# A change to a kernel

A Trainium2 kernel in raw Bass. Each change is traced through the code before it is run; then its result is given, and at the end why.

## The inputs

From the reference program:

~~~python
kernel_name = 'mk_xattn_ffn_d4_seqx_r8_7de162'
~~~

The reference program's inputs, by name, type and shape:

~~~text
x: float32 [16, 64, 256]
ctx_2048: float32 [16, 64, 256]
L0_xattn_w: float32 [256]
L0_xattn_u: float32 [256]
L0_ffn_W_gate: float32 [16, 256]
L0_ffn_W_qkv: float32 [768, 256]
L1_xattn_wq: float32 [256, 256]
L1_xattn_bq: float32 [256]
L1_xattn_wkv: float32 [512, 256]
L1_xattn_bkv: float32 [512]
L1_xattn_wp: float32 [256, 256]
L1_xattn_bp: float32 [256]
L1_ffn_input2: float32 [256, 256]
L1_ffn_scale: float32 []
L1_ffn_scale1: float32 []
L2_ffn_w_gate_up: float32 [2048, 256]
L2_ffn_w_proj: float32 [256, 1024]
L3_ffn_gate_w: float32 [8, 256]
L3_ffn_w1: float32 [8, 896, 256]
L3_ffn_w2: float32 [8, 256, 896]
L3_ffn_w3: float32 [8, 896, 256]
~~~

## The kernel

This version passes the check below. Parts that the changes do not touch are left out, as marked.

~~~python
from contextlib import ExitStack
import concourse.bass as bass
from concourse import mybir
F32 = mybir.dt.float32
BF16 = mybir.dt.bfloat16
I32 = mybir.dt.int32
U32 = mybir.dt.uint32
ALU = mybir.AluOpType
ACT = mybir.ActivationFunctionType
AX = mybir.AxisListType
P = 128
B, T, D = 16, 64, 256
N = B * T
NT = N // P
KC = D // P
# ... lines 16 to 23 left out
TU = P // DH
# ... lines 25 to 40 left out
    def link(self, ins):
        self.n = self.n + 1
        ins.then_inc(self.sem, 1)
        self.eng.wait_ge(self.sem, self.n)
def program(nc, x, ctx_2048, ctx_channels, L0_xattn_w, L0_xattn_u, L0_ffn_W_gate, L0_ffn_W_qkv, L1_xattn_wq, L1_xattn_bq,
            L1_xattn_wkv, L1_xattn_bkv, L1_xattn_wp, L1_xattn_bp, L1_ffn_input2, L1_ffn_scale, L1_ffn_scale1,
            L2_ffn_w_gate_up, L2_ffn_w_proj, L3_ffn_gate_w, L3_ffn_experts, out):
    with ExitStack() as ctx:
# ... lines 49 to 58 left out
        X = sb("X", [P, NT * D])
        XN = sb("XN", [P, NT * D])
        ident = sb("ident", [P, P])
        identb = sb("identb", [P, P], BF16)
        stats = sb("stats", [P, NT * 6])
# ... lines 64 to 70 left out
        def carve(*shape, dt=F32, at=None):
# ... lines 72 to 75 left out
            if at is None:
                top[0] -= words
                at = top[0]
            assert at >= 0, "the shared region is full"
# ... lines 80 to 89 left out
        bank = [ctx.enter_context(nc.psum_tensor(f"bank{i}", [P, 1024], F32)) for i in range(4)]
        def ps(b, lo=0, hi=512):
            return bank[b // 2][:, 512 * (b % 2) + lo:512 * (b % 2) + hi]
        C = carve(NT * D)
        CT = carve(KC, N)
        XT = carve(KC, N)
# ... lines 96 to 99 left out
        wpT = carve(KC, D)
# ... lines 101 to 114 left out
        x_done = sem("residual_tiles_done")
# ... lines 116 to 154 left out
        s_att = Signals("attention_")
# ... lines 156 to 236 left out
        before = small(P // 2).bitcast(BF16)
# ... lines 238 to 247 left out
        xb = [wide[:, D * j:D * j + D] for j in range(2)]
        xbT = [wide[:, 2 * D + D * j:3 * D + D * j] for j in range(2)]
        yb = [wide[:, 4 * D + D * j:5 * D + D * j] for j in range(2)]
        silu8 = wide[:, 6 * D:6 * D + I8]
        HB8 = [wide[:, 6 * D + I8 * (j + 1):6 * D + I8 * (j + 2)] for j in range(2)]
        HT8 = [XN[:, I8 * j:I8 * j + I8] for j in range(2)]
        YG = region[:, 0:2 * NT * D].rearrange("p (k t d) -> p k t d", k=2, t=NT)
        lo_hot = wide[:, 0:NT * P].bitcast(BF16).rearrange("p (j l) -> p j l", l=P)
        hi_hot = small(2 * NT * 2 * SLOTS // 2).bitcast(BF16).rearrange("p (j v s) -> p j v s", v=2, s=SLOTS)
        lane_no, slot_no, tile_base = small(P), small(SLOTS), small(2 * NT)
        slot_of, lane_of, posk = small(2, NT), small(2, NT), small(2, NT)
        lane_1 = small(1)
        spare_row = small(SLOTS)
        source = small(SLOTS)
        spare = small(SLOTS)
        assert at8[0] <= 20 * D - KC * E8
        to_row = sb("to_row", [P, SLOTS], U32)
        from_row = sb("from_row", [P, SLOTS], U32)
        xn_dram = nc.dram_tensor("norm_rows", (N, D), F32, kind="Internal").ap()
        ys_dram = nc.dram_tensor("choice_results", (ROWS8, D), F32, kind="Internal").ap()
        s_moe = Signals("moe_")
        def tile_stats(e, s, i):
            e.wait_ge(x_done, NT * (s - 1) + i + 1)
            e.bn_stats(stats[:, 6 * i:6 * i + 6], X[:, D * i:D * i + D])
        def vec_norm(e, ch, s, first=0):
            if s and s != 5:
                e.wait_ge(x_done, NT * s)
            for i in range(first, NT):
                if s == 5:
                    e.wait_ge(x_done, NT * (s - 1) + i + 1)
                last = e.bn_stats(stats[:, 6 * i:6 * i + 6], X[:, D * i:D * i + D])
            ch.link(last)
            for i in range(NT):
                last = e.bn_aggr(meanvar[:, 2 * i:2 * i + 2], stats[:, 6 * i:6 * i + 6])
            ch.link(last)
            e.tensor_scalar(vareps[:, :], meanvar[:, 1:2 * NT:2], 1e-5, None, ALU.add).then_inc(s_var, NT)
            norm_tiles(e, s, 0, NT)
        def norm_tiles(e, s, lo, hi):
            e.wait_ge(s_rstd, NT * s + hi)
            for i in range(lo, hi):
# ... lines 288 to 296 stand in the diff
            e.tensor_scalar(vareps[:, lo:hi], meanvar[:, 2 * lo + 1:2 * hi:2], 1e-5, None, ALU.add).then_inc(s_var, hi - lo)
        def pool_norm(e, s, lo=0, hi=NT):
            e.wait_ge(s_var, NT * s + hi)
            e.tensor_tensor(rstd[:, lo:hi], vareps[:, lo:hi], half_neg[:, lo:hi], ALU.pow).then_inc(s_rstd, hi - lo)
        def quantise(e, ch, src, dst, sc):
            ch.link(e.tensor_reduce(sc[:, 0:1], src, AX.X, ALU.max, apply_absolute_value=True))
            ch.link(e.tensor_scalar(sc[:, 1:2], sc[:, 0:1], 1.0 / 127.0, 1e-8, ALU.mult, ALU.max))
            ch.link(e.reciprocal(sc[:, 2:3], sc[:, 1:2]))
            ch.link(e.tensor_scalar(dst, src, sc[:, 2:3], 127.0, ALU.mult, ALU.min))
            ch.link(e.tensor_scalar(dst, dst, -127.0, MAGIC, ALU.max, ALU.add))
            return e.tensor_scalar(dst, dst, MAGIC, sc[:, 1:2], ALU.subtract, ALU.mult)
        def quantise_in_psum(e, ch, src, dst, sc):
            ch.link(e.tensor_reduce(sc[:, 0:1], src, AX.XY, ALU.max, apply_absolute_value=True))
            ch.link(e.tensor_scalar(sc[:, 1:2], sc[:, 0:1], 1.0 / 127.0, 1e-8, ALU.mult, ALU.max))
            ch.link(e.reciprocal(sc[:, 2:3], sc[:, 1:2]))
            ch.link(e.tensor_scalar(src, src, sc[:, 2:3], 127.0, ALU.mult, ALU.min))
            ch.link(e.tensor_scalar(src, src, -127.0, MAGIC, ALU.max, ALU.add))
            return e.tensor_scalar(dst.rearrange("p (h d) -> p h d", d=HD), src, MAGIC, sc[:, 1:2], ALU.subtract, ALU.mult)
        def round_f8(e, ch, v, m, out_):
            ch.link(e.tensor_scalar(m.bitcast(U32), v.bitcast(U32), 0x7F800000, None, ALU.bitwise_and))
            ch.link(e.tensor_scalar(m, m, 2.0 ** -6, 1.5 * 2.0 ** 20, ALU.max, ALU.mult))
            ch.link(e.tensor_tensor(v, v, m, ALU.add))
            ch.link(e.tensor_tensor(v, v, m, ALU.subtract))
            ch.link(e.tensor_scalar(m, v, F8_PAST, 0.0, ALU.mult, ALU.mult))
            return e.tensor_tensor(out_, v, m, ALU.add)
        def split3(e, ch, src, rest, parts):
            ch.link(e.tensor_copy(parts[0], src))
            ch.link(e.tensor_tensor(rest, src, parts[0], ALU.subtract))
            ch.link(e.tensor_copy(parts[1], rest))
            ch.link(e.tensor_tensor(rest, rest, parts[1], ALU.subtract))
            return e.tensor_copy(parts[2], rest)
        def w_blocks():
            def flat(dst, raw, rows):
                blocks = [raw[:, r, P * c:P * c + P] for c in range(KC) for r in range(rows)]
                d = dst.rearrange("p a b -> p (a b)")
                return [(d[:, 512 * g:512 * g + 512], blocks[4 * g:4 * g + 4]) for g in range(len(blocks) // 4)]
            return flat(wqT, wq_raw, 2) + flat(wpT, wp_raw, 2)
        def pool_attention(e, ch, s):
            def kbd(i):
                if NT * s + i >= 2:
                    e.wait_ge(s_att["scores_made"], NT * s + i - 1)
                for c in range(1 if s == 0 else KC):
                    src = kTs if s == 0 else KT[:, c, P * i:P * i + P]
                    last = e.tensor_tensor(KBD[i % 2][c], src.unsqueeze(1).broadcast_to([P, HC, P]),
                                           headmask.unsqueeze(2).broadcast_to([P, HC, P]), ALU.mult)
                last.then_inc(s_att["key_blocks"], 1)
            if s == 0:
                for t in range(NT + 1):
                    if t >= 1:
                        e.wait_ge(s_att["key_T_ready"], t)
                        kbd(t - 1)
                    if t < NT:
                        e.wait_ge(s_att["kv_selected"], t + 1)
                        if t >= 1:
                            e.wait_ge(s_att["key_T_in_psum"], t)
                        e.tensor_copy(krep, SEL[:, t, 0:HD].unsqueeze(1).broadcast_to([P, HC, HD])).then_inc(s_att["key_repeated"], 1)
                    if t >= 1:
                        pool_context_part(e, ch, 0, t - 1)
            else:
                pool_norm(e, 2, 0, 4)
                e.wait_ge(s_att["k_ready"], 2 * KC)
                e.wait_ge(s_att["v_copied"], NT)
                e.wait_ge(s_att["norm_quantised"], 4)
                for i in range(NT):
                    kbd(i)
                    e.tensor_tensor(V[:, i, :], V[:, i, :], bvrow, ALU.add).then_inc(s_att["v_ready"], 1)
                    e.wait_ge(s_att["v_ready"], i + 1)
                    if i == 1:
                        pool_norm(e, 2, 4, NT)
                    pool_context_part(e, ch, 1, i - 1)
                    if i >= 2:
                        pool_blank_keys(e, ch, i - 2)
                for i in range(NT):
                    xi = X[:, D * i:D * i + D]
                    e.tensor_tensor(xi, xi, bprow, ALU.add).then_inc(s_att["bias_added"], 1)
        def pe_attention(e, s, token_to_channel, turn_half, project_half):
            e.wait_ge(s_wt, 2)
            e.wait_ge(s_loaded["wqkv"], 32)
# ... lines 375 to 383 stand in the diff
                turn_half(XN, hf, first)
            def queries(hf, first):
                e.wait_ge(s_turned, TURN["att1"] + KC * (hf + 1))
                project_half(wqT, 0, XT, hf, first, s_att["q_in_psum"])
            def key_value(i):
                if i >= 2:
                    e.wait_ge(s_att["kv_selected"], i - 1)
                    e.wait_ge(s_att["key_T_ready"], i - 1)
                if i >= 4:
                    e.wait_ge(s_att["out_normalised"], NT * s + i - 3)
                if i == 0:
                    e.wait_ge(s_turned, TURN["att0"] + KC)
                    e.wait_ge(x_done, NT)
                for c in range(KC):
                    e.matmul(ps(4 + i % 2, 288, 288 + H), XT[:, c, P * i:P * i + P], wgT[:, c, :],
                             start=(c == 0), stop=(c == KC - 1))
                for c in range(KC):
                    last = e.matmul(ps(6 + i % 2), XT[:, c, P * i:P * i + P], wqkvT[:, c, D:3 * D],
                                    start=(c == 0), stop=(c == KC - 1))
                last.then_inc(s_att["kv_made"], 1)
            def key_T(i):
                e.wait_ge(s_att["key_repeated"], i + 1)
                if i >= 4:
                    e.wait_ge(s_att["out_normalised"], NT * s + i - 3)
                e.transpose(ps(4 + i % 2, 320, 320 + P), krep.rearrange("p a b -> p (a b)"), ident[:, :]).then_inc(s_att["key_T_in_psum"], 1)
            def sbank(i):
                return bank[0 if s == 0 or i % 2 == 0 else 3]
            def scores(i):
                e.wait_ge(s_att["key_blocks"], NT * s + i + 1)
                if s == 0:
                    if i == 0:
                        e.wait_ge(s_att["q_ready"], 4)
                    if i >= 1:
                        e.wait_ge(s_att["scores_shifted"], NT * s + i)
                else:
                    if i == 0:
                        e.wait_ge(s_att["q_ready"], 6)
                        e.wait_ge(s_att["scores_shifted"], NT)
                    if i == 4:
# ... lines 423 to 436 left out
            def probs_T(i):
# ... lines 438 to 441 left out
                for j in range(8):
                    last = e.transpose(bank[1][:, P * j:P * j + P], PR[i % 2][:, P * j:P * j + P], ident[:, :])
# ... lines 444 to 457 left out
                        last = e.matmul(ps(4 + i % 2, w * j, w * j + w)[T * b:T * b + T, :],
                                        PT[:, P * j + T * b:P * j + T * b + T], VBD[i % 2][:, b, 0 if s == 0 else j, :],
                                        start=True, stop=True)
                last.then_inc(s_att["values_made"], 1)
            if s == 0:
                key_value(0)
                for hf in range(2):
                    e.wait_ge(s_turned, TURN["att0"] + KC * (hf + 1))
                    project_half(wqkvT, 0, XT, hf, KC * hf, s_att["q_in_psum"])
            L = 1 if s == 0 else 0
            for t in range(NT + 5):
                for f, lag in ((scores, 1 + L), (key_T, 1), (values, 3 + L), (probs_T, 2 + L)):
                    if s == 1 and t == 3 and f is values:
                        queries(1, 4)
                    if 0 <= t - lag < NT and not (s == 1 and f is key_T):
                        f(t - lag)
                if s == 0 and 1 <= t < NT:
                    key_value(t)
                if s == 0 and t == NT + 2:
                    e.wait_ge(s_att["kv_selected"], NT)
                    quantised_T(0, 6)
                if s == 0 and t == NT + 3:
                    queries(0, 6)
                if s == 1 and t == 2:
                    e.wait_ge(s_att["out_normalised"], NT)
                    quantised_T(1, 4)
                if s == 1 and t == NT:
                    e.wait_ge(s_att["out_quantised"], 4)
                    e.wait_ge(s_att["scores_shifted"], 2 * NT - 1)
                    turn_half(XN, 0, 0)
                if s == 1 and t in (NT + 1, NT + 2):
                    e.wait_ge(s_turned, TURN["att1out"] + KC)
                    for i in range(2):
                        out_project(2 * (t - NT - 1) + i)
            if s == 1:
                e.wait_ge(s_att["out_quantised"], NT)
                e.wait_ge(s_att["scores_shifted"], 2 * NT)
                turn_half(XN, 1, 6)
                e.wait_ge(s_turned, TURN["att1out"] + 2 * KC)
                e.wait_ge(s_att["probs_T_scalar"], 2 * NT)
# ... lines 498 to 503 stand in the diff
            def quantised_T(hf, first):
                leave_half(XT, hf, first, s_turn, s_turned, base=TURN["att1"])
            def queries(hf, first):
                leave_half(QT, hf, first, s_att["q_in_psum"], s_att["q_ready"], bqcol, base=4)
            def gate_sum(i):
                e.wait_ge(s_att["gates_read"], i + 1)
                if i >= 1:
                    e.wait_ge(s_att["kv_selected"], i)
                e.activation(gate[:, 4, :], gate[:, 3, :], ACT.Exp, bias=nmx[:, 0:1],
                             accum_out=gate[:, 5, 0:1]).then_inc(s_att["gate_sum_ready"], 1)
            def key_T(i):
                e.wait_ge(s_att["key_T_in_psum"], i + 1)
                if i >= 1:
                    e.wait_ge(s_att["key_blocks"], NT * s + i)
                e.activation(kTs, ps(4 + i % 2, 320, 320 + P), ACT.Copy).then_inc(s_att["key_T_ready"], 1)
            def probs(i):
                e.wait_ge(s_att["scores_shifted"], NT * s + i + 1)
                if i >= 2:
                    e.wait_ge(s_att["probs_turned_in_psum"], NT * s + i - 1)
                e.activation(PR[i % 2], SS[i % 2], ACT.Exp, scale=HD ** -0.5).then_inc(s_att["probs_ready"], 1)
            def value_blocks(i):
                if i == 0:
                    e.wait_ge(s_att["consts"], 4)
                    if s == 1:
                        e.wait_ge(s_att["values_made"], NT)
                if i >= 2:
                    e.wait_ge(s_att["values_made"], NT * s + i - 1)
                if s == 0:
                    e.wait_ge(s_att["kv_selected"], i + 1)
                else:
                    e.wait_ge(s_att["v_ready"], i + 1)
                for b in range(2):
                    for h2 in range(2):
                        if s == 0:
                            dst = VBD[i % 2][T * h2:T * h2 + T, b, 0, (HD + 1) * h2:(HD + 1) * h2 + HD]
                            src = SEL[T * b:T * b + T, i, HD:2 * HD]
                        else:
                            dst = VBD[i % 2][T * h2:T * h2 + T, b, :, (HD + 1) * h2:(HD + 1) * h2 + HD]
                            src = V[T * b:T * b + T, i, :].rearrange("p (j h d) -> p j h d", h=2, d=HD)[:, :, h2, :]
                        last = e.activation(dst, src, ACT.Copy)
                last.then_inc(s_att["value_blocks"], 1)
            def probs_T(i):
                e.wait_ge(s_att["probs_turned_in_psum"], NT * s + i + 1)
                if i >= 1:
                    e.wait_ge(s_att["values_made"], NT * s + i)
                e.activation(PT[:, 0:512], bank[1][:, 0:512], ACT.Copy).then_inc(s_att["probs_T_scalar"], 1)
            if s == 0:
                gate_sum(0)
                leave(QT, 0, s_att["q_in_psum"], s_att["q_ready"])
            L = 1 if s == 0 else 0
            for t in range(NT + 5):
                if s == 1 and t == 3:
                    queries(1, 4)
                for f, lag in ((key_T, 1), (value_blocks, 2 + L), (probs, 1 + L), (probs_T, 2 + L)):
                    if 0 <= t - lag < NT and not (s == 1 and f is key_T):
                        f(t - lag)
                if s == 0 and 1 <= t < NT:
                    gate_sum(t)
                if s == 0 and t == NT + 2:
                    quantised_T(0, 6)
                if s == 0 and t == NT + 3:
                    queries(0, 6)
                if s == 1 and t == 2:
                    quantised_T(1, 4)
                if s == 1 and t == NT:
                    leave_half(XT, 0, 0, s_turn, s_turned, base=TURN["att1out"])
                if s == 1 and t in (NT + 1, NT + 2):
                    e.wait_ge(s_chan["ctx_parts_stored"], 16 * 5 * NT)
# ... lines 572 to 577 stand in the diff
                e.wait_ge(s_xn, 2 * NT + hi)
                amax, scale, inv = (gate[:, j, lo:hi] for j in range(3))
                half = XN[:, D * lo:D * hi]
                ch.link(e.tensor_reduce(amax, half.rearrange("p (t d) -> p t d", d=D), AX.X, ALU.max,
                                        apply_absolute_value=True))
                ch.link(e.tensor_scalar(scale, amax, 1.0 / 127.0, 1e-8, ALU.mult, ALU.max))
                ch.link(e.reciprocal(inv, scale))
                for i in range(lo, hi):
                    xi = XN[:, D * i:D * i + D]
                    last = e.tensor_scalar(xi, xi, inv[:, i - lo:i - lo + 1], 127.0, ALU.mult, ALU.min)
                ch.link(last)
                ch.link(e.tensor_scalar(half, half, -127.0, MAGIC, ALU.max, ALU.add))
                for i in range(lo, hi):
                    xi = XN[:, D * i:D * i + D]
                    e.tensor_scalar(xi, xi, MAGIC, scale[:, i - lo:i - lo + 1], ALU.subtract, ALU.mult)\
                        .then_inc(s_att["norm_quantised"], 1)
            def select(i):
                lg = ps(4 + i % 2, 288, 288 + H)
                e.wait_ge(s_att["kv_made"], i + 1)
                if i == 0:
                    e.wait_ge(s_att["consts"], 4)
                if i >= 1:
                    e.wait_ge(s_att["gate_sum_ready"], i)
                ch.link(e.tensor_copy(gate[:, 3, :], lg))
                lg = gate[:, 3, :]
                e.tensor_reduce(nmx[:, 0:1], lg, AX.X, ALU.max, negate=True).then_inc(s_att["gates_read"], 1)
                e.wait_ge(s_att["gates_read"], i + 1)
                ch.link(e.tensor_scalar(gate[:, 0, :], lg, nmx[:, 0:1], 0.0, ALU.add, ALU.is_ge))
                ch.link(e.tensor_tensor(gate[:, 1, :], gate[:, 0, :], revh, ALU.mult))
                ch.link(e.tensor_reduce(gate[:, 5, 1:2], gate[:, 1, :], AX.X, ALU.max))
                ch.link(e.tensor_scalar(gate[:, 2, :], gate[:, 1, :], gate[:, 5, 1:2], None, ALU.is_equal))
                ind = gate[:, 2, :].unsqueeze(2).broadcast_to([P, H, HD])
                for sv in range(2):
                    last = e.tensor_tensor(tmp[:, D * sv:D * sv + D].rearrange("p (h d) -> p h d", d=HD),
                                           ps(6 + i % 2, D * sv, D * sv + D).rearrange("p (h d) -> p h d", d=HD),
                                           ind, ALU.mult)
                ch.link(last)
                e.wait_ge(s_att["gate_sum_ready"], i + 1)
                e.reciprocal(gate[:, 5, 2:3], gate[:, 5, 0:1])
                ch.link(e.tensor_reduce(SEL[:, i, :].rearrange("p (s d) -> p s d", d=HD),
                                        tmp.rearrange("p (s h d) -> p s d h", h=H, d=HD), AX.X, ALU.add))
                e.tensor_scalar(SEL[:, i, HD:2 * HD], SEL[:, i, HD:2 * HD], gate[:, 5, 2:3], None, ALU.mult).then_inc(s_att["kv_selected"], 1)
            def shift(i):
# ... lines 621 to 624 left out
                ch.link(e.tensor_reduce(gate[:, 6, :], src, AX.X, ALU.max))
# ... lines 626 to 634 left out
            def normalise(i):
                e.wait_ge(s_att["values_made"], NT * s + i + 1)
                o = ps(4 + i % 2, 0, H * (HD + 1)).rearrange("p (h d) -> p h d", d=HD + 1)
                ch.link(e.reciprocal(rec.unsqueeze(2), o[:, :, HD:HD + 1]))
                out_ = o[:, :, 0:HD]
                if s == 0:
                    dst = OA[:, i, :]
                    e.tensor_tensor(dst.rearrange("p (h d) -> p h d", d=HD), out_,
                                    rec.unsqueeze(2).broadcast_to([P, H, HD]), ALU.mult).then_inc(s_att["out_normalised"], 1)
                    e.wait_ge(s_att["out_normalised"], i + 1)
                    xi = X[:, D * i:D * i + D]
                    e.tensor_tensor(xi, xi, dst, ALU.add).then_inc(x_done, 1)
                    if i % 4:
                        tile_stats(e, 2, i - 1)
                else:
                    ch.link(e.tensor_tensor(out_, out_, rec.unsqueeze(2).broadcast_to([P, H, HD]), ALU.mult))
                    quantise_in_psum(e, ch, out_, XN[:, D * i:D * i + D], gate[:, 7, 0:4]).then_inc(s_att["out_quantised"], 1)
            L = 1 if s == 0 else 0
            for t in range(NT + 5):
                for f, lag in ((shift, 1 + L), (normalise, 3 + L), (probs_T, 2 + L)):
                    if 0 <= t - lag < NT:
                        f(t - lag)
                if s == 0 and t < NT:
                    select(t)
                if s == 0 and t == NT:
                    e.wait_ge(x_done, NT + 4)
                    norm_variance(e, ch, 2, 0, 4, first=3)
                if s == 0 and t == NT + 1:
                    quantise_norm(0, 4)
                if s == 0 and t == NT + 2:
                    vec_f8_weights(e, ch)
                if s == 0 and t == NT + 3:
                    e.wait_ge(x_done, 2 * NT)
                    norm_variance(e, ch, 2, 4, NT, first=NT - 1)
                if s == 1 and t == 1:
                    quantise_norm(4, NT)
        def vec_middle(e, ch):
            def stats_behind(s, i, lo):
                if i > lo:
                    tile_stats(e, s, i - 1)
# ... lines 675 to 688 stand in the diff
                    xi = X[:, D * i:D * i + D]
                    e.scalar_tensor_tensor(xi, ps(i // 2, D * (i % 2), D * (i % 2) + D), fsc[:, 4:5], xi,
                                           ALU.mult, ALU.add).then_inc(x_done, 1)
                    stats_behind(4, i, lo)
                variance(4, lo, hi)
            def round_half(hf):
                cols = slice(N * hf, N * hf + N)
                e.wait_ge(s_xn, 3 * NT + 4 * hf + 4)
# ... lines 697 to 706 stand in the diff
            split_q(e, ch, 0, qrest[0])
            round_half(1)
            split_q(e, ch, 1, qrest[0])
            add_f8(4, NT)
            norm_tiles(e, 4, 4, NT)
        def vec_f8_weights(e, ch):
            e.wait_ge(s_f8["weights_loaded"], 48)
            ch.link(e.reciprocal(fsc[:, 2:4], fsc[:, 0:2]))
            ch.link(e.tensor_tensor(fsc[:, 4:5], fsc[:, 2:3], fsc[:, 3:4], ALU.mult))
            w = q2_raw.rearrange("p a b -> p (a b)")
            ch.link(e.tensor_scalar(w, w, fsc[:, 1:2], None, ALU.mult))
            round_f8(e, ch, w, q2_tmp, q2.rearrange("p a b -> p (a b)")).then_inc(s_f8["weights_rounded"], 1)
        def pe_f8(e):
            for hf in range(2):
                e.wait_ge(s_f8["norm_rounded"], hf + 1)
                for c in range(KC):
                    for j in range(4):
                        i = 4 * hf + j
                        last = e.transpose(ps(4 + KC * hf + c).bitcast(BF16)[:, P * j:P * j + P],
                                           q1[:, D * i + P * c:D * i + P * c + P], identb[:, :])
                    last.then_inc(s_f8["turned_in_psum"], 1)
                e.wait_ge(s_f8["weights_rounded"], 1)
                e.wait_ge(s_f8["turned_ready"], KC * hf + KC)
                e.wait_ge(x_done, 2 * NT + 4 * hf + 4)
                for i in range(4 * hf, 4 * hf + 4):
                    for c in range(KC):
                        last = e.matmul(ps(i // 2, D * (i % 2), D * (i % 2) + D), q1T[:, c, P * i:P * i + P], q2[:, c, :],
                                        start=(c == 0), stop=(c == KC - 1))
                    last.then_inc(s_f8["projected"], 1)
        def act_f8(e):
            def turned_f8(hf):
                for c in range(KC):
                    g = KC * hf + c
# ... lines 740 to 745 stand in the diff
            act_blanks(e, QS[0:2], False)
            turned_f8(0)
            act_blanks(e, QS[2:4], True)
            for c in range(2):
                act_ternary_cast(e, c)
                act_ternary_load(e, c + 2)
            e.activation(VT1[:, :, :, DH:2 * DH], ident[:, 0:1].broadcast_to([P, KC * (UNITS + 1) * DH]).rearrange(
                "p (c u k) -> p c u k", c=KC, k=DH), ACT.Copy, bias=1.0, scale=0.0)
            e.activation(VT1[:, :, UNITS, 0:DH], ident[:, 0:KC * DH].rearrange("p (c k) -> p c k", c=KC), ACT.Copy,
                         bias=1.0, scale=0.0).then_inc(s_chan["value_columns"], 1)
            e.wait_ge(s_loaded["ctxT"], 16)
            e.activation(VT1[:, :, 0:UNITS, 0:DH], CT.rearrange("p c (u k) -> p c u k", k=DH), ACT.Copy)\
                .then_inc(s_chan["value_columns"], 1)
            turned_f8(1)
        ROWS = 9 * DH
        PAIRS = UNITS // 2
        TP5 = TU // 2
        QSCALE = DH ** -0.5
        def sp_parts(e, i, dram, parts, stored):
            for j in range(dram.shape[0]):
                e.dma_start(dram[j, :, TU * i:TU * i + TU, :].rearrange("k u d -> u k d"),
                            parts[j % 3][:, D * i:D * i + D]).then_inc(stored, 16)
        def sp_context_parts(e, i):
            e.wait_ge(s_chan["ctx_split"], 1 + 2 * i // NT)
            sp_parts(e, i, c_dram, cpart, s_chan["ctx_parts_stored"])
        def sp_first_keys(e):
            e.wait_ge(s_chan["fill_ready"], 1)
            e.wait_ge(s_chan["stack_blanks"], 1)
            for r in range(RING):
                e.dma_start(KS[r][ROWS:ROWS + 3, :, :], fill5[32:35, :].rearrange("p (u d) -> p u d", d=D))\
                    .then_inc(s_chan["key_ones"], 16)
            for i in range(RING):
                sp_stack_k(e, i)
        def sp_stack_k(e, i):
            if i >= RING:
                e.wait_ge(s_chan["scores_T_made"], TP5 * (i - RING + 1))
            for r in range(3):
                e.dma_start(KS[i % RING][3 * DH * r:3 * DH * (r + 1), :, :],
                            c_dram[r:r + 3, :, TU * i:TU * i + TU, :].rearrange("j k u d -> (j k) u d"))\
                    .then_inc(s_chan[f"stacked{i % RING}"], 16)
# ... lines 786 to 827 left out
        def values_in(e, i):
# ... lines 829 to 831 left out
            if i >= SETS:
                e.wait_ge(x_done, 4 * NT + i - SETS + 1)
            v = o_dram[i].rearrange("q (g r) d -> (q g) r d", g=4)
            for dst, lo in ((NUM5, 0), (DEN5, DH)):
                e.dma_start(dst[i % SETS], v[:, lo:lo + DH, :])\
# ... lines 837 to 857 left out
        def act_blanks(e, stacks, signal):
            for s in stacks:
                rows = s[64:P, :, :].rearrange("p u d -> p (u d)").bitcast(F32)
                last = e.activation(rows, ident[64:P, 0:1].broadcast_to([P - 64, STACK]), ACT.Copy, scale=0.0)
# ... lines 862 to 884 left out
        def pe_channel(e):
            e.wait_ge(x_done, 3 * NT + 4)
# ... lines 887 to 898 left out
            def maxima_T(w):
# ... lines 900 to 904 left out
                e.transpose(turned_maxima(i), nmax[i % 2], ident[:, :]).then_inc(s_chan["maxima_turned"], 1)
            def scores_T(w):
                i = w // TP5
                if w == 0:
                    e.wait_ge(x_done, 4 * NT)
# ... lines 910 to 936 left out
        def act_channel(e):
# ... lines 938 to 942 left out
            def values(w):
# ... lines 944 to 949 left out
                e.activation(OALL[i % 2][:, q % 4, :], ps(6, 0, D), ACT.Copy).then_inc(s_chan["values_copied"], 1)
# ... lines 951 to 974 left out
        def add_values(e, ch, i):
            e.wait_ge(s_chan["sums_inverted"], i + 1)
            ch.link(e.tensor_tensor(NUM5[i % SETS], NUM5[i % SETS], DEN5[i % SETS], ALU.mult))
            xi = X[:, D * i:D * i + D]
            e.tensor_tensor(xi, xi, NUM5[i % SETS], ALU.add).then_inc(x_done, 1)
        def vec_channel(e, ch):
# ... lines 981 to 984 left out
            def maxima(w):
                i = w // TP5
                for u in range(2):
# ... lines 988 to 991 left out
                    at_ = KC * (n % TU)
                    e.tensor_reduce(nmax[i % 2][:, at_:at_ + KC], score_bank("scores", n).rearrange("p (c n) -> p c n", c=KC),
                                    AX.X, ALU.max, negate=True).then_inc(s_chan["maxima_ready"], 1)
# ... lines 995 to 1006 left out
            def weights(w):
                for first, c in WEIGHTS.items():
                    if 0 <= w - first < 4:
                        vec_ternary_step(e, ch, c, w - first)
# ... lines 1011 to 1035 left out
        def act_ternary_cast(e, c):
            e.wait_ge(s_tern[f"weights_loaded{c % 2}"], 16 * (c // 2 + 1))
            if c == 0:
                e.wait_ge(x_done, 3 * NT)
            e.activation(tern[:, ternary_slices(c)[0]], traw[c % 2], ACT.Copy).then_inc(s_tern["weights_cast"], 1)
        def vec_ternary_step(e, ch, c, step):
            cols, g = ternary_slices(c)
            w = tern[:, cols]
            if step == 0:
                e.wait_ge(s_tern["weights_cast"], c + 1)
                if c == 0:
                    e.wait_ge(x_done, 4 * NT)
                ch.link(e.tensor_reduce(tscale[:, g], by_group(w), AX.X, ALU.add, apply_absolute_value=True))
# ... lines 1049 to 1073 left out
        def vec_ternary(e, ch):
# ... lines 1075 to 1093 left out
            def hidden_T(i):
                e.wait_ge(s_tern["hidden_turned"], i + 1)
                if i >= 2:
                    e.wait_ge(s_tern["projected"], i - 1)
                e.tensor_copy(HT6[i % 2][:, 512:1024], bank[2][:, 512:1024]).then_inc(s_tern["hidden_T_vector"], 1)
            def add(i):
                e.wait_ge(s_tern["projected"], i + 1)
                e.wait_ge(s_tern["rms_inverted"], i + 1)
                xi = X[:, D * i:D * i + D]
                e.scalar_tensor_tensor(xi, ps(6 + i % 2, 0, D), sinv[:, i:i + 1], xi, ALU.mult, ALU.add).then_inc(x_done, 1)
# ... lines 1104 to 1124 left out
        def act_ternary(e, ch, turned):
            for g, (dst, _) in enumerate(t6_blocks()):
                e.wait_ge(s_tern["weights_turned"], g + 1)
                e.activation(dst, ps(g % 4 + 4).bitcast(BF16), ACT.Copy).then_inc(s_tern["weights_T_ready"], 1)
# ... lines 1129 to 1140 left out
            def hidden_T(i):
                e.wait_ge(s_tern["hidden_turned"], i + 1)
                if i >= 2:
                    e.wait_ge(s_tern["projected"], i - 1)
                e.activation(HT6[i % 2][:, 0:512], bank[2][:, 0:512], ACT.Copy).then_inc(s_tern["hidden_T_scalar"], 1)
            tile_steps([(gate_silu, 0), (square, 0), (hidden_T, 1)])
        def pe_ternary(e, token_to_channel):
# ... lines 1148 to 1158 left out
            def gate_up(i):
                e.wait_ge(s_tern["norm_split"], i + 1)
                for hf in range(2):
# ... lines 1162 to 1165 left out
                    for j in range(3):
                        for c in range(KC):
                            for gu in range(2):
                                lo = H6 * gu + 512 * hf
                                last = e.matmul(bank[hf][:, 512 * gu:512 * gu + 512], x6[j][:, c, P * i:P * i + P],
                                                guT[:, c, lo:lo + 512], start=(j == 0 and c == 0), stop=(j == 2 and c == KC - 1))
                    last.then_inc(s_tern["gate_up_made"], 1)
            def hidden_T(i):
# ... lines 1174 to 1177 left out
                for k in range(H6 // P):
                    last = e.transpose(bank[2][:, P * k:P * k + P], H6B[i % 2][:, P * k:P * k + P], ident[:, :])
                last.then_inc(s_tern["hidden_turned"], 1)
            def project(i):
                e.wait_ge(s_tern["hidden_T_scalar"], i + 1)
                e.wait_ge(s_tern["hidden_T_vector"], i + 1)
                if i >= 2:
                    e.wait_ge(x_done, 5 * NT + i - 1)
# ... lines 1186 to 1188 left out
                last.then_inc(s_tern["projected"], 1)
            tile_steps([(gate_up, 0), (hidden_T, 1), (project, 2)])
        def pe_batch(e):
# ... lines 1192 to 1202 left out
            def values(i):
                e.wait_ge(s_batch["values_weighed"], i + 1)
                if i >= 2:
                    e.wait_ge(x_done, 6 * NT + i - 1)
# ... lines 1207 to 1222 left out
        def vec_batch(e, ch):
            vec_norm(e, ch, 6, NT - 1)
            def maxima(i):
# ... lines 1226 to 1228 left out
                ch.link(e.tensor_reduce(nmax7[:, i % 2, :], bank[i % 2][:, :].rearrange("p (j d) -> p j d", d=D), AX.X,
# ... lines 1230 to 1242 left out
            def add(i):
                e.wait_ge(s_batch["values_made"], i + 1)
                xi = X[:, D * i:D * i + D]
                e.tensor_tensor(xi, xi, ps(4 + i % 2, 0, D), ALU.add).then_inc(x_done, 1)
# ... lines 1247 to 1252 left out
        def sp_experts(e):
            e.wait_ge(x_done, 6 * NT)
            e.dma_start(gwT, L3_ffn_gate_w).then_inc(s_moe["router_loaded"], 16)
            for x8 in range(E8):
                if x8 == E8 - 2:
                    e.wait_ge(x_done, 7 * NT)
# ... lines 1259 to 1266 left out
        def slot_steps(e, fns):
            most = 4
            first = most + 2 + most % 2
            last = first + (SLOTS - first) // 2 * 2
# ... lines 1271 to 1274 left out
            for w in range(first):
                step(w, w % 2, True)
            with e.Fori(first, last, 2) as w:
# ... lines 1278 to 1316 left out
        def vec_experts(e, ch):
# ... lines 1318 to 1327 left out
            ch.link(e.tensor_reduce(v["mx"], r["lg"], AX.X, ALU.max))
            e.tensor_tensor(r["lg"], r["lg"], per_tile(v["mx"]), ALU.subtract).then_inc(s_moe["logits_shifted"], 1)
            e.wait_ge(s_moe["logits_exp"], 1)
            ch.link(e.tensor_reduce(v["z"], r["ex"], AX.X, ALU.add))
            ch.link(e.reciprocal(v["rz"], v["z"]))
            ch.link(e.tensor_tensor(r["pr"], r["ex"], per_tile(v["rz"]), ALU.mult))
            for src, m, o in (("pr", "m1", "o1"), ("p2", "m2", "o2")):
                ch.link(e.tensor_reduce(v[m], r[src], AX.X, ALU.max))
                ch.link(e.tensor_tensor(r["m"], r[src], per_tile(v[m]), ALU.is_equal))
                ch.link(e.tensor_tensor(r["key"], r["m"], per_expert(rev8), ALU.mult))
                ch.link(e.tensor_reduce(v["k"], r["key"], AX.X, ALU.max))
# ... lines 1339 to 1360 left out
            for k, o in enumerate(("o1", "o2")):
                ch.link(e.tensor_tensor(r["sel"], r["pos"], r[o], ALU.mult))
                ch.link(e.tensor_reduce(posk[:, k, :], r["sel"], AX.X, ALU.add))
# ... lines 1364 to 1377 left out
            ch.link(e.tensor_reduce(etf, cmp8, AX.X, ALU.add))
# ... lines 1379 to 1406 left out
            for i in range(NT):
                e.wait_ge(s_moe[f"results_in{i // 2}"], 32)
                xi = X[:, D * i:D * i + D]
                ch.link(e.scalar_tensor_tensor(xi, YG[:, 0, i, :], weight8[:, 0, i:i + 1], xi, ALU.mult, ALU.add))
                e.scalar_tensor_tensor(xi, YG[:, 1, i, :], weight8[:, 1, i:i + 1], xi, ALU.mult, ALU.add).then_inc(x_done, 1)
        def act_experts(e, turned):
# ... lines 1413 to 1420 left out
            def rows_T(s, par):
# ... lines 1422 to 1424 left out
                e.activation(xbT[par], ps(6, 0, D), ACT.Copy).then_inc(s_moe["rows_T_ready"], 1)
# ... lines 1426 to 1432 left out
            def hidden_T(s, par):
# ... lines 1434 to 1436 left out
                e.activation(HT8[par][:, 0:512], bank[2][:, 0:512], ACT.Copy).then_inc(s_moe["hidden_T_scalar"], 1)
# ... lines 1438 to 1440 left out
        def pe_experts(e, token_to_channel):
# ... lines 1442 to 1459 left out
            def rows_T(s, par):
# ... lines 1461 to 1463 left out
                for c in range(KC):
                    last = e.transpose(ps(6, P * c, P * c + P), xb[par][:, P * c:P * c + P], ident[:, :])
# ... lines 1466 to 1481 left out
            def hidden_T(s, par):
# ... lines 1483 to 1486 left out
                for k in range(I8 // P):
                    last = e.transpose(bank[2][:, P * k:P * k + P], HB8[par][:, P * k:P * k + P], ident[:, :])
# ... lines 1489 to 1508 left out
        def _(e):
            for hf in range(2):
                tiles_in(e, hf, X[:, :], x, f"x{hf}")
# ... lines 1512 to 1525 left out
            e.wait_ge(x_done, NT)
# ... lines 1527 to 1537 left out
            for i in range(NT):
                e.wait_ge(x_done, NT * (STAGES - 1) + i + 1)
                e.dma_start(out_tiles[i], X[:, D * i:D * i + D]).then_inc(s_out, 16)
            e.wait_ge(s_out, 16 * NT)
        @block.gpsimd
        def _(e):
            ch = Chain(e, s_pool)
            e.memset(half_neg[:, :], -0.5)
            ch.link(e.memset(ident[:, :], 0.0))
            ch.link(e.affine_select(out=ident[:, :], in_=ident[:, :], compare_op=ALU.not_equal, fill=1.0, base=0,
                                    pattern=[[-1, P]], channel_multiplier=1))
            e.tensor_copy(identb[:, :], ident[:, :]).then_inc(s_ident, 1)
# ... lines 1550 to 1591 left out
        def _(e):
            e.wait_ge(s_ident, 1)
            def turn_half(src, hf, first):
                for c in range(KC):
                    for j in range(4):
                        i = 4 * hf + j
                        last = e.transpose(ps(first + c, P * j, P * j + P), src[:, D * i + P * c:D * i + P * c + P],
                                           ident[:, :])
                    last.then_inc(s_turn, 1)
            def project_half(w, lo, src, hf, first, done):
                for f in range(KC):
                    for c in range(KC):
                        last = e.matmul(ps(first + f), w[:, c, lo + P * f:lo + P * f + P], src[:, c, 512 * hf:512 * hf + 512],
                                        start=(c == 0), stop=(c == KC - 1))
                    last.then_inc(done, 1)
            def token_to_channel(src, first, ready, base):
                for hf in range(2):
                    e.wait_ge(ready, base + 4 * (hf + 1))
                    turn_half(src, hf, first + KC * hf)
# ... lines 1611 to 1624 left out
            for g, (_, srcs) in enumerate(blocks):
# ... lines 1626 to 1628 left out
                at_ = 0
                for srcb in srcs:
                    n = srcb.shape[0]
                    last = e.transpose(ps(g % 4, at_, at_ + n), srcb, ident[0:n, 0:n])
                    at_ += n
                last.then_inc(s_wps, 1)
            for u, (c, hf) in enumerate(UNITS_WKV):
# ... lines 1636 to 1638 left out
                for j in range(4):
                    i = 4 * hf + j
                    last = e.transpose(ps(4 + u, P * j, P * j + P), NUM[c][:, P * i:P * i + P], ident[:, :])
# ... lines 1642 to 1650 left out
        def _(e):
# ... lines 1652 to 1656 left out
            def turned(dst, first, what):
                leave(dst, first, s_turn, s_turned, base=TURN[what])
            def leave(dst, first, full, done, bias=None, base=0):
                for hf in range(2):
                    leave_half(dst, hf, first + KC * hf, full, done, bias, base)
            def leave_half(dst, hf, first, full, done, bias=None, base=0):
                for c in range(KC):
                    e.wait_ge(full, base + KC * hf + c + 1)
                    d = dst[:, c, 512 * hf:512 * hf + 512]
                    if bias is None:
                        e.activation(d, ps(first + c), ACT.Copy).then_inc(done, 1)
                    else:
                        e.activation(d, ps(first + c), ACT.Identity, bias=bias[:, c:c + 1]).then_inc(done, 1)
            for c in range(KC):
                ch.link(e.activation(DEC[c][:, 0:N], ident[:, 0:1].broadcast_to([P, N]), ACT.Identity, bias=wcol[:, c:c + 1], scale=0.0))
                e.activation(DEC[c][:, 0:N:T], ident[:, 0:N // T], ACT.Copy, bias=NEG, scale=0.0).then_inc(s_dec, 1)
            turned(XT, 4, "wkv")
# ... lines 1674 to 1684 left out
            for j in range(NT // 2):
                e.wait_ge(s_att["v_in_psum"], 2 * j + 2)
                e.activation(V[:, 2 * j:2 * j + 2, :].rearrange("p t d -> p (t d)"), ps(j), ACT.Copy)\
                    .then_inc(s_att["v_copied"], 2)
            for g, (dst, srcs) in enumerate(w_blocks()):
                e.wait_ge(s_wps, g + 1)
                n = dst.shape[1]
                e.activation(dst, ps(g % 4, 0, n), ACT.Copy).then_inc(s_wt, 1)
# ... lines 1693 to 1700 left out
        def _(e):
# ... lines 1702 to 1706 left out
            for hf in range(2):
                e.wait_ge(s_loaded[f"x{hf}"], 16)
                norm_variance(e, ch, 0, 4 * hf, 4 * hf + 4)
# ... lines 1710 to 1721 left out
            for u, (c, hf) in enumerate(UNITS_WKV):
                cols, after = wkv_cols(c, hf), wkv_cols(c, hf, 1)
                e.wait_ge(s_turned, TURN["wkv"] + u + 1)
                ch.link(e.tensor_tensor_scan(O[c][:, after], DEC[c][:, cols], XT[:, c, cols], NEG, ALU.add, ALU.max))
                ch.link(e.tensor_tensor(G[c][:, cols], XT[:, c, cols], O[c][:, cols], ALU.subtract))
                e.memset(G[c][:, 512 * hf:512 * hf + 512:T], -NEG).then_inc(s_g, 1)
            weight(1)
            Xv = X[:, :].rearrange("p (t d) -> p t d", d=D)
            def out_tiles(u):
# ... lines 1731 to 1733 left out
                e.tensor_tensor(xs, xs, ps(4 + u).rearrange("p (t d) -> p t d", d=P), ALU.add).then_inc(x_done, 2)
            for u, (c, hf) in enumerate(UNITS_WKV):
# ... lines 1736 to 1751 left out
                if u == 2:
                    out_tiles(0)
                    out_tiles(1)
                    e.wait_ge(x_done, 4)
                    norm_variance(e, ch, 1, 0, 4)
# ... lines 1757 to 1759 left out
            e.wait_ge(x_done, NT)
            norm_variance(e, ch, 1, 4, NT)
# ... lines 1762 to 1797 left out
~~~

## The check

Each version is built for the chip and then run in the instruction-level simulator with its race detector on. The run must end, and the outputs must be finite and agree with the reference within bounds. A version can fail by a data race, a semaphore race, a deadlock, NaN or inf, wrong values, a read of memory that it has not written, or a refusal by the build. The simulator fills memory that was never written with NaN and refuses most reads of bytes that still belong to an earlier tile.

## Change 1, to the kernel above

~~~diff
--- before.py
+++ after.py
@@ -288,9 +288,11 @@
                 e.tensor_scalar(XN[:, D * i:D * i + D], X[:, D * i:D * i + D], meanvar[:, 2 * i:2 * i + 1],
                                 rstd[:, i:i + 1], ALU.subtract, ALU.mult).then_inc(s_xn, 1)
         def norm_variance(e, ch, s, lo, hi, first=None):
-            for i in range(lo if first is None else first, hi):
+            first = lo if first is None else first
+            for i in range(first, hi):
                 last = e.bn_stats(stats[:, 6 * i:6 * i + 6], X[:, D * i:D * i + D])
-            ch.link(last)
+            if first < hi:
+                ch.link(last)
             for i in range(lo, hi):
                 last = e.bn_aggr(meanvar[:, 2 * i:2 * i + 2], stats[:, 6 * i:6 * i + 6])
             ch.link(last)
@@ -375,9 +377,12 @@
             if s == 0:
                 token_to_channel(XN, 0, s_xn, NT)
             def out_project(i):
+                if i == 0:
+                    e.wait_ge(s_att["bias_added"], NT)
+                at_ = ps(i // 2, D * (i % 2), D * (i % 2) + D)
+                e.matmul(at_, ident[:, :], X[:, D * i:D * i + D], start=True, stop=False)
                 for c in range(KC):
-                    last = e.matmul(ps(i // 2, D * (i % 2), D * (i % 2) + D), XT[:, c, P * i:P * i + P], wpT[:, c, :],
-                                    start=(c == 0), stop=(c == KC - 1))
+                    last = e.matmul(at_, XT[:, c, P * i:P * i + P], wpT[:, c, :], start=False, stop=(c == KC - 1))
                 last.then_inc(s_att["projected"], 1)
             def quantised_T(hf, first):
                 e.wait_ge(s_att["norm_quantised"], 4 * hf + 4)
@@ -498,6 +503,10 @@
                 e.wait_ge(s_att["probs_T_vector"], 2 * NT)
                 for i in range(4, NT):
                     out_project(i)
+        def residual(e, lo, hi):
+            for i in range(lo, hi):
+                e.wait_ge(s_att["projected"], i + 2 - i % 2)
+                e.activation(X[:, D * i:D * i + D], ps(i // 2, D * (i % 2), D * (i % 2) + D), ACT.Copy).then_inc(x_done, 1)
         def act_attention(e, ch, s, leave, turned, leave_half):
             if s == 0:
                 turned(XT, 0, "att0")
@@ -572,6 +581,7 @@
                     act_blanks(e, KS[t - NT - 1:t - NT], False)
             if s == 1:
                 leave_half(XT, 1, 6, s_turn, s_turned, base=TURN["att1out"])
+                residual(e, 0, 4)
         def vec_attention(e, ch, s):
             def quantise_norm(lo, hi):
                 norm_tiles(e, 2, lo, hi)
@@ -675,14 +685,13 @@
             def variance(s, lo, hi):
                 e.wait_ge(x_done, NT * (s - 1) + hi)
                 norm_variance(e, ch, s, lo, hi, first=hi - 1)
-            def add_attention(lo, hi):
-                e.wait_ge(s_att["bias_added"], NT)
+            def attention_stats(lo, hi):
                 for i in range(lo, hi):
                     e.wait_ge(s_att["projected"], i + 2 - i % 2)
-                    xi = X[:, D * i:D * i + D]
-                    e.tensor_tensor(xi, xi, ps(i // 2, D * (i % 2), D * (i % 2) + D), ALU.add).then_inc(x_done, 1)
-                    stats_behind(3, i, lo)
-                variance(3, lo, hi)
+                    last = e.bn_stats(stats[:, 6 * i:6 * i + 6], ps(i // 2, D * (i % 2), D * (i % 2) + D))
+                ch.link(last)
+                norm_variance(e, ch, 3, lo, hi, first=hi)
+                e.wait_ge(x_done, 2 * NT + hi)
             def add_f8(lo, hi):
                 for i in range(lo, hi):
                     e.wait_ge(s_f8["projected"], i + 2 - i % 2)
@@ -697,10 +706,10 @@
                 ch.link(e.tensor_scalar(f8a, XN[:, cols], fsc[:, 0:1], None, ALU.mult))
                 ch.link(round_f8(e, ch, f8a, f8b, q1[:, cols]))
                 e.sem_inc(s_f8["norm_rounded"], 1)
-            add_attention(0, 4)
+            attention_stats(0, 4)
             norm_tiles(e, 3, 0, 4)
             round_half(0)
-            add_attention(4, NT)
+            attention_stats(4, NT)
             add_f8(0, 4)
             norm_tiles(e, 3, 4, NT)
             norm_tiles(e, 4, 0, 4)
@@ -740,6 +749,7 @@
                     e.wait_ge(s_f8["turned_in_psum"], g + 1)
                     e.activation(q1T[:, c, 512 * hf:512 * hf + 512], ps(4 + g).bitcast(BF16)[:, 0:512], ACT.Copy).then_inc(s_f8["turned_ready"], 1)
             act_blanks(e, KS[2:4], True)
+            residual(e, 4, NT)
             for c in range(2):
                 act_ternary_load(e, c)
             e.wait_ge(s_att["projected"], NT)
~~~

### Trace

1. Hunks in order.
- `norm_variance`: the first link becomes conditional on `first < hi`. It touches `stats`, `meanvar`, `vareps`.
- `out_project`: a new wait on `bias_added`, then an identity matmul of X with `start=True`. The two projection matmuls become `start=False`. It touches PSUM banks 0 to 3 and reads X.
- New `residual` on ScalarE: reads banks 0 to 3, writes X, increments `x_done`.
- `act_attention(1)`: ends with `residual(e, 0, 4)`.
- `vec_middle`: `add_attention` goes. `attention_stats` reads PSUM by `bn_stats`, aggregates, then waits on `x_done`. Both calls change.
- `act_f8`: `residual(e, 4, NT)` after `act_blanks(KS[2:4], True)`.

2. `norm_variance(3, 0, 4, first=4)`: the loop is empty, so `if first < hi` skips the link. `last` is then set by the `bn_aggr` loop over 0..3 and linked. The four `bn_stats` were linked by `ch.link(last)` in `attention_stats`. VectorE is strict FIFO, so the wait on the fourth also covers the first three. Second call: 4..7 with `first=8`, same shape. Other callers have `first` of `lo`, 3 or 7, below `hi`; they are unchanged.

3. Arithmetic of the identity matmul. `e.matmul(at_, ident[:, :], X[:, D * i:D * i + D], start=True, stop=False)` has a 128x128 stationary and a 128x256 moving operand, and computes ident.T @ X = X. The output is 256 fp32 columns, half a bank. Both operands are fp32 SBUF tensors. Then c=0 and c=1 add with `start=False`, and c=1 has `stop=True`. The result is X + bias + projection, the value the removed VectorE add formed.

4. Do two groups in one bank disturb each other? Tiles 0 and 1 share bank 0. Tile 1's `start=True` clears the bits of the whole 2 KiB bank, but tile 0 has already received its third matmul, and matmuls complete in program order. Data is kept, only bits go. Tile 1's own columns are set again by its identity matmul before its c=0. Tiles 6 and 7 in bank 3 behave the same.

5. Is X complete when TensorE reads it? Pool increments `bias_added` once per tile, 8 in all. `if i == 0: e.wait_ge(s_att["bias_added"], NT)` stands before the first read, and `out_project(0)` is the first call, at t = 9. Later tiles follow on the same queue. Closed.

6. Can that wait close a cycle? At t = 9 TensorE has issued scores(7), values(6) and probs_T(7), but not values(7). Pool's bias loop follows `kbd(7)`, whose wait is `scores_made` >= 14, and `v_ready`, which Pool itself raises. scores(7) already required `key_blocks` 16, hence kbd(7). The remaining Pool calls are `pool_context_part(1, 6)` and `pool_blank_keys(5)`, whose bodies are left out. Nothing printed makes Pool wait for values(7) or a projection.

7. ScalarE order. `residual(0, 4)` waits `projected` 2, 2, 4, 4, all raised by TensorE at t = 9 and 10. Before it, `leave_half(XT, 1, 6, ...)` needs `turn_half(XN, 1, 6)`, which needs `out_quantised` 8, raised by VectorE in `vec_attention`, before `attention_stats`. VectorE then waits `x_done` 20, supplied by this residual. `residual(4, NT)` waits 6, 6, 8, 8; those projections need `TURN["att1out"] + 2 * KC`, which ScalarE raised earlier. No cycle in the printed lines.

8. X hazards. ScalarE overwrites tile i after `projected` passes i, and that increment is on the last matmul of the group, later than the identity matmul that reads X. VectorE reads X in `norm_tiles(3, 0, 4)` after `e.wait_ge(x_done, 2 * NT + hi)` = 20. `add_f8(0, 4)` comes after the wait for 24. Closed.

9. Up to 32, `x_done` now has two incrementers. Stage 2 ends at 16, ScalarE takes it to 24, and `add_f8` starts on VectorE only after waiting for 24. So no VectorE increment can stand in for a ScalarE one: 17..24 are ScalarE, 25..32 VectorE.

10. Does `x_done` still protect PSUM? `pe_f8` writes banks 0 and 1 after `x_done` 20. That formerly meant VectorE had read them; now it means only ScalarE. The `bn_stats` reads are covered by `e.wait_ge(s_f8["norm_rounded"], hf + 1)`: `round_half(0)` follows `attention_stats(0, 4)` on VectorE, and `round_half(1)` follows `attention_stats(4, NT)`. Banks 2 and 3 are therefore safe at hf = 1.

11. `x_done` = 24 formerly implied VectorE had passed `round_half(0)`; ScalarE can now reach 24 earlier. Besides `pe_f8` (step 10) and VectorE itself, the printed waiter is `act_ternary_cast(0)`, with `x_done` >= 3 * NT. It stands after `turned_f8(0)`, which waits on `turned_in_psum`, which follows `norm_rounded` 1. ScalarE therefore still runs behind `round_half(0)`. What `tern` overlaps is left out, but the only newly unordered VectorE work is `attention_stats(4, NT)`, on `stats`, `meanvar`, `vareps` and PSUM. SP waits in left-out lines cannot be checked.

12. XN reuse: `norm_tiles(3, 0, 4)` overwrites XN tiles 0..3, turned at t = 8 before `projected` 4. Tiles 4..7 are overwritten after `projected` 8, later than `turn_half(XN, 1, 6)`. Closed.

13. Do ScalarE and VectorE meet in one bank? Both `residual` and `attention_stats` wait for the same `projected` value and read `ps(i // 2, ...)`, with nothing ordering them against each other. The Trainium skill's PSUM page says that on silicon two engines on one bank and quadrant in the same cycle collide, reads against reads included. This hazard stays open for the chip. Both accesses are reads, so there is no conflicting write in the usual data-race sense.

14. Do the streams coincide? For tiles 0..3 VectorE starts as soon as `quantise_in_psum(7)` is issued. ScalarE must first wait for eight transposes and copy two 512-column blocks, so it probably comes after the four short `bn_stats`. For tiles 4..7 VectorE first does norm and `round_half(0)`, a long chain, while ScalarE has only two blank fills. ScalarE is probably finished first. Overlap in time looks unlikely, though nothing forbids it.

15. Operand legality: `bn_stats` reading fp32 PSUM on VectorE has one PSUM input. The ScalarE Copy from PSUM to SBUF is fp32. No new memory is allocated.

16. Weighing. Values, semaphore counts, PSUM write ordering and progress close on printed lines. The riskiest new access is the pair of unordered reads of banks 0 to 3. PSUM rewrites behind them close with `e.wait_ge(s_f8["norm_rounded"], hf + 1)`, but the pair itself closes on no line and would be a bank conflict if the detector counts two readers. The forecast is a pass, with B as the main alternative.

Verdict before the run: it passes the check (chance of passing: 66 in 100).

### Result

The version failed with a data race.

~~~text
PsumBankConflict: PSUM bank conflict (core 0): Activation READ(bank0) and the earlier DVE READ(bank0) both use PSUM bank 0, partitions 0-31, and nothing orders them: the earlier instruction is DVE instruction #417 and engine Activation is only synchronized with DVE instructions through #415.
Prior Instruction I-6680 : DVE BNStats wait:S[attention_projected]>=2 out=[dt.float32@stats_set+6:[[48, 128], [1, 6]]] in=[dt.float32@bank0_set+256:[[1024, 128], [1, 256]]] 
Current Instruction I-5185 : ACT Activation wait:S[attention_projected]>=2 out=[dt.float32@X_set:[[2048, 128], [1, 256]]] in=[dt.float32@bank0_set:[[1024, 128], [1, 256]], 0, 1, 0] func=ActivationFunctionType.Copy  update:S[residual_tiles_done]++1
~~~

## Trying a fix

Step 13 already found this: nothing orders `residual` against `attention_stats`. The DVE read of `bank0` at +256 is tile 1 and the Activation read at +0 is tile 0, both behind `attention_projected` >= 2. ScalarE must wait for both `bn_stats` of a bank, including at banks 1 to 3.

~~~diff
--- before.py
+++ after.py
@@ -507,4 +507,5 @@
             for i in range(lo, hi):
                 e.wait_ge(s_att["projected"], i + 2 - i % 2)
+                e.wait_ge(s_att["stats_read"], i + 2 - i % 2)
                 e.activation(X[:, D * i:D * i + D], ps(i // 2, D * (i % 2), D * (i % 2) + D), ACT.Copy).then_inc(x_done, 1)
         def act_attention(e, ch, s, leave, turned, leave_half):
@@ -689,6 +690,6 @@
                 for i in range(lo, hi):
                     e.wait_ge(s_att["projected"], i + 2 - i % 2)
-                    last = e.bn_stats(stats[:, 6 * i:6 * i + 6], ps(i // 2, D * (i % 2), D * (i % 2) + D))
-                ch.link(last)
+                    e.bn_stats(stats[:, 6 * i:6 * i + 6], ps(i // 2, D * (i % 2), D * (i % 2) + D)).then_inc(s_att["stats_read"], 1)
+                e.wait_ge(s_att["stats_read"], hi)
                 norm_variance(e, ch, 3, lo, hi, first=hi)
                 e.wait_ge(x_done, 2 * NT + hi)
~~~

Each bank's two `bn_stats` reads now complete before ScalarE reads either tile, and VectorE returns to that bank only in `add_f8`, behind `x_done` 24. `stats_read` reaches 4 and 8, and the wait for `hi` replaces the chain link. VectorE waits for `x_done` only after raising these counts, so no printed cycle appears. The added semaphore likely comes from `Signals` on first use. Left-out Pool waits and a hidden second fault are the remaining risks; a pass is favoured. Chance of passing: 84 in 100.

The patched version passed the check.

The run confirms that `stats_read` removes the conflict and that its counts of 4 and 8 close no cycle; the patched version was not run on a chip. It cures the fault and keeps the change, and it also places `residual(e, 4, NT)` behind `round_half(0)` on VectorE. "ScalarE must wait for both" is too strong: VectorE could instead wait for ScalarE's copies. Lazy creation by `Signals` was a guess at left-out lines.

## Why change 1 failed

The conflict message supplies the deciding rule: two engines that use one PSUM bank on the same partitions must be ordered, even when both only read. A wait on TensorE's result orders each reader after the producer and leaves the readers free against each other. Before the change, `add_attention` on VectorE was the only reader of these results.

A chip can be harmed too. The PSUM page of the Trainium skill reports that overlapping ScalarE and VectorE reads of one bank and quadrant raise `PSUM_COLLISION`, with mostly wrong data, disjoint columns included. Whether the two streams would meet in time was not tested.

The trace in hindsight. Step 13 cited the page's read-against-read rule, then weakened its finding with "no conflicting write in the usual data-race sense". Whether the check counts two readers was an unchecked assumption, and the cited rule needs no write. The result reports such a pair as a failure.

Step 14 weighed durations and called the overlap unlikely. Guessed timing gives no ordering. Step 16 named the pair as the riskiest access, yet forecast a pass on the hope that two readers would not count.

The two identical `projected` waits, with `e.wait_ge(x_done, 2 * NT + hi)` placed after the `bn_stats` reads, showed before the run that no semaphore separated the engines. The counts in steps 5 to 9 hold on recount, and the rewrites of step 10 are ordered by `norm_rounded` as it says. The patched version keeps them and adds the missing order between the readers.

To carry over. When a change lets two engines use one PSUM bank on the same partitions, look for waits that order their accesses against each other, directly or through another engine. A shared wait on the producer, disjoint columns, reads on both sides or estimated durations do not order them.
